# A change to a kernel

A Trainium2 kernel in raw Bass. Each change is traced through the code before it is run; then its result is given, and at the end why.

## The kernel

This version passes the check below. Parts that the changes do not touch are left out, as marked.

~~~python
from contextlib import ExitStack
import concourse.bass as bass
from concourse import mybir
P = 128
B, S, D, F = 4, 512, 256, 1024
H, DH = 16, 16
NT = S // P
ND = D // P
NF = F // P
A = 64
E16, E8 = 16, 8
GH = 4
NG = H // GH
HH = H // 2
UNITS = H * NT
QUADS = UNITS // GH
# ... lines 17 to 20 left out
PARTS_Q = 5
PARTS_K = 3
STACK = [(0, 2, 0, 0), (2, 3, 1, 0), (5, 3, 2, 0)]
# ... lines 24 to 37 left out
ATTENTIONS = [(0, 0), (1, 0), (2, 0), (0, 1), (3, 0), (1, 1), (2, 1), (3, 1)]
ATT = {sl: a for a, sl in enumerate(ATTENTIONS)}
ALL_UNITS = UNITS * len(ATTENTIONS)
BIASED = {a: n for n, a in enumerate(a for a, (_, l) in enumerate(ATTENTIONS) if l == 1)}
TURN_LAG = 2
ACT_LAG = 3
VEC_LAG = 3
SUM_AT = 9
VALUES_AT = 7 + 2
SPREAD_AT = 13
SPREAD_COPY_AT = 14
NORM_AT = 15
OUT_AT = NORM_AT - 2 * GH + 1
EVENTS = []
# ... lines 52 to 69 stand in the diff
    at(t + 1, "a", "feature_half", s, k)
def plan_qkv(t, s, l):
    at(t, "pe", "qk", s, l, 0)
    at(t, "pe", "qk", s, l, 1)
    at(t + 3, "pe", "qk", s, l, 2)
    at(t + 3, "pe", "qk", s, l, 3)
    for i in range(4):
        u = t + 1 + 3 * (i // 2)
        at(u, "a", "hi", s, l, i)
        at(u + 1, "v", "rest", s, l, i)
        at(u + 1, "a", "mid", s, l, i)
        at(u + 2, "v", "lo", s, l, i)
    at(t + 4, "pe", "v", s, l, 0)
    at(t + 6, "pe", "v", s, l, 1)
    at(t + 5, "v", "v", s, l, 0)
    at(t + 7, "v", "v", s, l, 1)
def plan_ffn(t, s, f):
    for j, (dt, da) in enumerate(zip((0, 0, 1, 2, 2, 4, 4, 4), (1, 1, 3, 3, 3, 5, 5, 5))):
        at(t + dt, "pe", "hidden", s, f, j)
        at(t + da, "a", "gelu", s, f, j)
    for i in range(NT):
        at(t + 6 + i, "pe", "ff_out", s, f, i)
    at(t + 8, "v", "ff_add", s, f, 0)
    at(t + 10, "v", "ff_add", s, f, 1)
def plan_out(t, s, l):
# ... lines 95 to 110 stand in the diff
    at(t + 2, "pe", "down", s)
    at(t + 2, "a", "down", s)
    at(t + 3, "pe", "expert", s)
    at(t + 3, "a", "expert", s)
# ... lines 115 to 148 stand in the diff
at(21, "pe", "setup")
at(22, "v", "setup_weights")
for _a, _stages in enumerate(BESIDE):
    if _a:
        plan_out(UNITS * _a + OUT_AT, *ATTENTIONS[_a - 1])
    for _t, _plan, _s in _stages:
        _plan(UNITS * _a + _t, _s)
LAST = max(e[0] for e in EVENTS)
FIRST = min(e[0] for e in EVENTS)
def dense_steps(engine):
    steps = {}
    for t, e, step, args in EVENTS:
        if e == engine:
            steps.setdefault(t, []).append((step, args))
    return steps
def order(engine, step, key):
    found = sorted(((t, n, key(args)) for n, (t, e, st, args) in enumerate(EVENTS) if e == engine and st == step),
                   key=lambda x: x[:2])
    out = {}
    for _, _, k in found:
        out.setdefault(k, len(out))
    return out
TURN = order("pe", "turn_tokens", lambda a: a)
NTH = {(s, k): sum(1 for x in TURN if x[1] == k and TURN[x] < n) for (s, k), n in TURN.items()}
FFN = order("pe", "hidden", lambda a: a[:2])
QKV = order("pe", "qk", lambda a: a[:2])
OUTP = order("pe", "project", lambda a: a[:2])
# ... lines 176 to 185 stand in the diff
        def sb(name, shape, dt=F32):
            return ctx.enter_context(nc.sbuf_tensor(name, shape, dt))
        def sem(name):
            return ctx.enter_context(nc.semaphore(name))
        ident = sb("ident", [P, P])
        causal = sb("causal", [P, P], BF16)
        identb = sb("identb", [P, P], BF16)
        wq = [sb(f"wq{l}", [P, ND, D]) for l in range(2)]
        wk = [sb(f"wk{l}", [P, ND, D]) for l in range(2)]
        wv = [sb(f"wv{l}", [P, ND, D]) for l in range(2)]
        wo = [sb(f"wo{l}", [P, NG, D]) for l in range(2)]
        bqk = [sb(f"bqk{l}", [P, 4]) for l in range(2)]
        bv = [sb(f"bv{l}", [P, D]) for l in range(2)]
        bo = [sb(f"bo{l}", [P, D]) for l in range(2)]
        b2 = [sb(f"b2_{l}", [P, D]) for l in range(2)]
        b1 = [sb(f"b1_{l}", [P, NF]) for l in range(3)]
# ... lines 202 to 208 left out
        exp_w = sb("exp_w", [A, A])
        exp_wt = sb("exp_wt", [A, A])
        exp_b = sb("exp_b", [A, 3])
        l2row = sb("l2row", [P, 3, D])
        ada = sb("ada", [P, 2 * D])
        gate = sb("gate", [P, B])
        idx = sb("idx", [1, 2 * B], I32)
        xy = [sb(f"xy{i}", [P, NT, D]) for i in range(B)]
# ... lines 217 to 219 left out
        qs = sb("qs", [P, H, S], BF16)
        ks = sb("ks", [P, H, S], BF16)
# ... lines 222 to 234 left out
        parts = [gT[:, 0:3, :].rearrange("p n t -> p (n t)").bitcast(BF16)[:, 3 * S * i:3 * S * (i + 1)]
# ... lines 236 to 239 left out
        stats = sb("stats", [P, NT, 6])
# ... lines 241 to 245 left out
        b_ada = scratch[0:B, 2, :]
        ada4 = scratch[0:B, 3, :]
        down_raw = scratch[0:A, 4, 0:D]
        up_raw = scratch[:, 4, D:D + ND * A].rearrange("p (c a) -> p c a", a=A)
        sin_t = scratch[:, 5, 0:96].rearrange("p (n b) -> p n b", b=B)
        tok_i = scratch[:, 5, 96:96 + B].bitcast(I32)
        freq = scratch[:, 5, 104:105]
        q_dram = nc.dram_tensor("q_parts", (H, PARTS_Q, DH, S), BF16).ap()
        k_dram = nc.dram_tensor("k_parts", (H, PARTS_K, DH, S), BF16).ap()
        ada_dram = nc.dram_tensor("ada_rows", (B, 2 * D), F32).ap()
        bank = [ctx.enter_context(nc.psum_tensor(f"bank{i}", [P, S], F32)) for i in range(8)]
        score_bank, turn_bank, ctx_bank, dense_bank = bank[0:2], bank[2:4], bank[4], bank[5:8]
        load_a = sem("load_a")
        load_b = sem("load_b")
        consts = sem("consts")
        setup_v = sem("setup_v")
        setup_p = sem("setup_p")
        setup_a = sem("setup_a")
# ... lines 264 to 270 stand in the diff
        w2_in = sem("w2_in")
        bias_in = [sem(f"bias_in{i}") for i in range(BIAS_RING)]
        masked = sem("masked")
        tok = [sem(f"tok{k}") for k in range(6)]
        t_psum = sem("t_psum")
        hT_a = sem("hT_a")
        hT_v = sem("hT_v")
        qk_psum = sem("qk_psum")
        v_psum = sem("v_psum")
        hi_done = sem("hi_done")
        rest_done = sem("rest_done")
        mid_done = sem("mid_done")
        lo_done = sem("lo_done")
        parts_out = [sem(f"parts_out{i}") for i in range(4)]
        stack_in = [sem(f"stack_in{i}") for i in range(2)]
        v_done = sem("v_done")
        s_psum = sem("s_psum")
# ... lines 288 to 305 left out
        ad_act = sem("ad_act")
# ... lines 307 to 311 left out
        def unit(U):
            a, u = divmod(U, UNITS)
            l = ATTENTIONS[a][1]
            g, t, j = u // (NT * GH), u // GH % NT, u % GH
            return a, l, g, t, j, GH * g + j, (t + 1) * P if l == 0 else S
        def bias_tile(U):
            return BIASED[U // UNITS] * QUADS + U % UNITS // GH
        def prob_of(U):
            _, l, _, _, j, _, n = unit(U)
            return prob[:, U % 3, 0:n] if l == 0 else bias[:, bias_tile(U) % BIAS_RING, j, :]
        def res_count(s, layer):
            name, n = {0: ("res_l0", 2), 2: ("res_l2", 1), 3: ("res_l3", 1)}[layer]
            total = 0
            for _, _, step, args in sorted((t, i, st, a) for i, (t, e, st, a) in enumerate(EVENTS)
                                           if e == "p" and st.startswith("res")):
                total += 2 if step == "res_l0" else 1
                if step == name and args[0] == s:
                    return total
        def load_bias(eng, n):
            a = [x for x in BIASED if BIASED[x] == n // QUADS][0]
            g, t = divmod(n % QUADS, NT)
            src = T["fside_Bx16xSxS_0"][ATTENTIONS[a][0], g * GH:(g + 1) * GH, t * P:(t + 1) * P, :]
            eng.dma_start(bias[:, n % BIAS_RING, :, :], src.rearrange("h p k -> p h k")).then_inc(bias_in[n % BIAS_RING], 16)
        @block.sync
        def _(sp):
            sp.dma_start(xy[0][:], T["x"][0].rearrange("(t p) d -> p t d", p=P)).then_inc(x_in[0], 16)
            sp.dma_start(norm_w[0][:, 0:2], T["L0_cond_gamma1"].rearrange("(c p) -> p c", p=P)).then_inc(load_a, 16)
            sp.dma_start(norm_w[0][:, 2:4], T["L0_cond_beta1"].rearrange("(c p) -> p c", p=P)).then_inc(load_a, 16)
            sp.dma_start(wq[0][:], T["L0_cond_Wq"].rearrange("(c p) n -> p c n", p=P)).then_inc(load_a, 16)
            sp.dma_start(wk[0][:], T["L0_cond_Wk"].rearrange("(c p) n -> p c n", p=P)).then_inc(load_a, 16)
            for c in range(2):
                sp.dma_start(bqk[0][:, 2 * c:2 * c + 1], T["L0_cond_bq"][c * P:(c + 1) * P].unsqueeze(1)).then_inc(load_a, 16)
                sp.dma_start(bqk[0][:, 2 * c + 1:2 * c + 2], T["L0_cond_bk"][c * P:(c + 1) * P].unsqueeze(1)).then_inc(load_a, 16)
            sp.dma_start(wv[0][:], T["L0_cond_Wv"].rearrange("(c p) n -> p c n", p=P)).then_inc(load_a, 16)
            sp.dma_start(bv[0][:], T["L0_cond_bv"].partition_broadcast(P)).then_inc(load_a, 16)
            sp.dma_start(idx[:, 0:B], T["itok_B_0_15"].unsqueeze(0)).then_inc(load_a, 16)
            sp.dma_start(idx[:, B:2 * B], T["itok_B_0_7"].unsqueeze(0)).then_inc(load_a, 16)
            for s in range(1, B):
                sp.dma_start(xy[s][:], T["x"][s].rearrange("(t p) d -> p t d", p=P)).then_inc(x_in[s], 16)
            def weights(n, w1_src, w2_src):
                if n:
                    sp.wait_ge(f1_psum, NF * n)
                sp.dma_start(w1[:], w1_src.rearrange("(c p) n -> p c n", p=P)).then_inc(w1_in, 16)
# ... lines 355 to 398 stand in the diff
                e8 = sp.value_load(idx[0:1, B + s:B + s + 1], min_val=0, max_val=E8 - 1)
                weights(FFN[s, 1], T["L2_cond_Wi"][bass.ds(e8, 1)].rearrange("a d f -> (a d) f"),
                        T["L2_cond_Wo"][bass.ds(e8, 1)].rearrange("a d f -> (a d) f"))
# ... lines 402 to 432 stand in the diff
        def _(pool):
            n_const = [0]
            def const(ins):
                n_const[0] += 1
                ins.then_inc(consts, 1)
                pool.wait_ge(consts, n_const[0])
            const(pool.memset(ident[:], 0.0))
            const(pool.affine_select(out=ident[:], in_=ident[:], compare_op=ALU.not_equal, fill=1.0, base=0,
                                     pattern=[[-1, P]], channel_multiplier=1))
            for l in range(2):
                const(pool.memset(wo[l][:], 0.0))
            assert n_const[0] == CONST_WO
            def late(dst, src):
                pool.dma_start(dst, src).then_inc(load_b, 16)
            late(tok_i, T["itok_B_34_63"].partition_broadcast(P))
# ... lines 448 to 457 left out
            assert n_const[0] == CONSTS
            late(w_ada, T["L3_cond_W_ada"].rearrange("(c p) n -> p c n", p=P))
            late(b_ada, T["L3_cond_b_ada"].partition_broadcast(B))
# ... lines 461 to 464 left out
            late(gate[:], T["condB_gatescore"].partition_broadcast(P))
            for l, name in enumerate(["L0", "L3"]):
                wo_rows = T[f"{name}_cond_Wo"].rearrange("(g j r) n -> j r g n", g=NG, j=GH)
                for j in range(GH):
                    late(wo[l][32 * j:32 * j + DH, :, :], wo_rows[j])
                late(bo[l][:], T[f"{name}_cond_bo"].partition_broadcast(P))
                late(b2[l][:], T[f"{name}_cond_b2"].partition_broadcast(P))
                late(b1[2 * l][:], T[f"{name}_cond_b1"].rearrange("(j p) -> p j", p=P))
# ... lines 473 to 476 left out
            late(ln1[:, 0, :], T["L1_cond_ln_gamma"].partition_broadcast(P))
            late(ln1[:, 1, :], T["L1_cond_ln_beta"].partition_broadcast(P))
# ... lines 479 to 484 left out
            late(bv[1][:], T["L3_cond_bv"].partition_broadcast(P))
# ... lines 486 to 489 left out
            pool.wait_ge(setup_p, 2)
            pool.tensor_scalar(bqk[1][:, 0:4:2], bqk[1][:, 0:4:2], 0.25, None, ALU.mult).then_inc(setup_p, 1)
            pool.wait_ge(setup_p, 3)
            pool.wait_ge(setup_v, SETUP_ADA)
            pool.dma_start(ada_dram, ada4).then_inc(ada_out, 16)
            pooled = [0]
            def res(ins):
                pooled[0] += 1
                ins.then_inc(res_pool, 1)
                pool.wait_ge(res_pool, pooled[0])
            def res_l0(s):
                pool.wait_ge(tok[1], NT * NTH[s, 1] + NT)
# ... lines 502 to 508 stand in the diff
                pool.wait_ge(tok[5], NT * NTH[s, 5] + NT)
                res(pool.tensor_tensor(xy[s][:], xy[s][:], b2[1][:].unsqueeze(1).broadcast_to([P, NT, D]), ALU.add))
            def mask_load(m):
                pool.dma_start(maskraw[:, m % 2, :],
                               T["mask_Bx1xSxS_bk0"][m // NT, 0, m % NT * P:(m % NT + 1) * P, :]).then_inc(mask_in[m % 2], 16)
            def mask_term(m):
                pool.wait_ge(mask_in[m % 2], 16 * (m // 2 + 1))
                pool.tensor_scalar(negmask[:, m % NT, :], maskraw[:, m % 2, :], NEG, None, ALU.mult).then_inc(mask_neg, 1)
                pool.wait_ge(mask_neg, m + 1)
                if m + 2 < NT * B:
                    mask_load(m + 2)
            def mask_quad(n):
# ... lines 521 to 527 left out
            steps, do = dense_steps("p"), {"res_l0": res_l0, "res_l2": res_l2, "res_l3": res_l3}
            for U in range(FIRST, LAST + 1):
                V = U + MASK_AHEAD
                if 0 <= V < ALL_UNITS and V // UNITS in BIASED and V % GH == 0:
                    n, s = bias_tile(V), ATTENTIONS[V // UNITS][0]
# ... lines 533 to 535 left out
                for step, args in steps.get(U, []):
                    do[step](*args)
        @block.scalar
        def _(act):
# ... lines 540 to 549 left out
                                   accum_out=rsum[:, U % ROW_RING:U % ROW_RING + 1]).then_inc(p_done, 1)
            def copy(U):
                a, l, g, t, j, hd, n = unit(U)
                act.wait_ge(pt_psum, U + 1)
                if U >= PT_RING:
                    act.wait_ge(ctx_psum, (U - PT_RING) // GH + 1)
                act.activation(pT[:, U % PT_RING, 0:n // P, :],
                               turn_bank[U % 2][:, 0:n].rearrange("p (k q) -> p k q", q=P),
                               ACT.Identity).then_inc(pt_a, 1)
                if U % GH == GH - 1 and a in BIASED and bias_tile(U) + BIAS_RING < BIAS_TILES:
                    load_bias(act, bias_tile(U) + BIAS_RING)
            def spread_copy(p):
                act.wait_ge(spread_psum, p + 1)
# ... lines 563 to 568 stand in the diff
                if w is None:
                    act.activation(hT[:, 0, :], dense_bank[0][:], ACT.Identity).then_inc(hT_a, 1)
                else:
                    act.activation(hT[:, 0, :], dense_bank[0][:], ACT.Identity, scale=norm_w[w][:, 0:1],
                                   bias=norm_w[w][:, 2:3]).then_inc(hT_a, 1)
            def hi(s, l, i):
                a = ATT[s, l]
                act.wait_ge(qk_psum, 4 * a + i + 1)
                n = PARTS_K if i % 2 else PARTS_Q
                if i >= 2:
                    act.wait_ge(parts_out[i - 2], 16 * n * (a + 1))
                elif a:
                    act.wait_ge(parts_out[i + 2], 16 * n * a)
                act.activation(parts[i % 2][:, 0, :], dense_bank[QK_BANK[i]][:], ACT.Identity,
                               bias=bqk[l][:, i:i + 1]).then_inc(hi_done, 1)
            def mid(s, l, i):
                act.wait_ge(rest_done, 4 * ATT[s, l] + i + 1)
                act.activation(parts[i % 2][:, 1, :], rest[i % 2], ACT.Identity).then_inc(mid_done, 1)
            def gelu(s, f, j):
                n = FFN[s, f]
                if j == 0:
# ... lines 590 to 596 stand in the diff
            def down(s):
                act.wait_ge(ad_psum, 5 * D2[s] + 2)
                act.activation(aT, dense_bank[0][0:A, :], ACT.Gelu, bias=down_b[:]).then_inc(ad_act, 1)
            def expert(s):
                act.wait_ge(ad_psum, 5 * D2[s] + 3)
                act.wait_ge(ad_wt, 2 * D2[s] + 2)
                act.activation(eT[0:A, :], dense_bank[1][0:A, :], ACT.Identity, bias=exp_b[:, 2:3]).then_inc(ad_act, 1)
            def store(s):
                act.wait_ge(ff_done, 2 * FFN[s, 2] + 2)
                act.dma_start(out[s].rearrange("(t p) d -> p t d", p=P), xy[s][:]).then_inc(stored, 16)
            def setup_sin():
                act.wait_ge(setup_v, SETUP_ANGLES)
                act.activation(sin_t[:, 14:16, :], sin_t[:, 12:14, :], ACT.Sin).then_inc(setup_a, 1)
# ... lines 610 to 616 stand in the diff
            for U in range(FIRST, max(LAST + 1, ALL_UNITS + NORM_AT)):
                V = U - ACT_LAG
                if 0 <= V < ALL_UNITS and V % 2 == 1:
                    copy(V)
                if 0 <= U < ALL_UNITS:
                    exponentials(U)
                V = U - SPREAD_COPY_AT
                if 0 <= V < ALL_UNITS and V % (2 * GH) == 0:
                    spread_copy(V // (2 * GH))
                if U == 16:
                    act.wait_ge(load_b, 16 * LOADS_B)
                    act.wait_ge(setup_p, 3)
                for step, args in steps.get(U, []):
                    do[step](*args)
            act.wait_ge(stored, 16 * B)
        @block.vector
        def _(v):
# ... lines 634 to 644 left out
            def setup_scale():
# ... lines 646 to 648 left out
                assert n_setup[0] == SETUP_SCALE
            def setup_angles():
# ... lines 651 to 667 left out
                assert n_setup[0] == SETUP_ANGLES
            def setup_silu():
# ... lines 670 to 673 left out
                assert n_setup[0] == SETUP_SILU
            def setup_weights():
                v.wait_ge(setup_t, 3)
                step(v.tensor_tensor(ada4, dense_bank[0][0:B, :], b_ada, ALU.add))
                step(v.tensor_scalar(ada4[:, 0:D], ada4[:, 0:D], 1.0, None, ALU.add))
                assert n_setup[0] == SETUP_ADA
                step(v.tensor_copy(down_t[:], dense_bank[1][:, 0:ND * A].rearrange("p (c a) -> p c a", a=A)))
                step(v.tensor_copy(up_t[0:A, :], dense_bank[2][0:A, 0:D]))
                assert n_setup[0] == SETUP_V
            def state(s, k):
                return x1 if k == 1 else xy[s]
            def stats_of(s, k, i):
                if k == 0:
                    v.wait_ge(x_in[s], 16)
                for t in (2 * i, 2 * i + 1):
                    count[0] += 1
                    v.bn_stats(stats[:, t, :], state(s, k)[:, t, :]).then_inc(vec, 1)
            def rsqrt(s, k, i):
                var, bits, guess, sq = nwt[:, 0, :], nwt[:, 1, :], rstd[:], nwt[:, 2, :]
                if i == 0:
                    v.wait_ge(vec, count[0])
                    for t in range(NT):
                        count[0] += 1
                        v.bn_aggr(mv[:, t, :], stats[:, t, :]).then_inc(vec, 1)
                    v.wait_ge(vec, count[0])
# ... lines 699 to 705 stand in the diff
            def norm_rows(k):
                return {3: (ln1[:, 0, :], ln1[:, 1, :]), 4: (l2row[:, 1, :], l2row[:, 2, :]),
                        5: (ada[:, 0:D], ada[:, D:2 * D])}[k]
            def apply(s, k, i):
                if k in (0, 1, 6):
                    for t in (2 * i, 2 * i + 1):
                        v.tensor_scalar(h[:, t, :], state(s, k)[:, t, :], mv[:, t, 0:1], rstd[:, t:t + 1],
                                        ALU.subtract, ALU.mult).then_inc(tok[min(k, 5)], 1)
# ... lines 714 to 720 stand in the diff
                                               op0=ALU.subtract, op1=ALU.mult).then_inc(vec, 1)
            def apply_late(s, k, i):
                y = xy[s]
                v.wait_ge(vec, count[0])
                for t in (2 * i, 2 * i + 1):
                    ins = v.scalar_tensor_tensor(out=y[:, t, :], in0=y[:, t, :], scalar=rstd[:, t:t + 1],
                                                 in1=norm_rows(k)[1], op0=ALU.mult, op1=ALU.add)
                    if k == 4:
                        count[0] += 1
                        ins.then_inc(vec, 1)
                    else:
                        ins.then_inc(tok[3 if k == 3 else 4], 1)
                if k == 4:
                    v.wait_ge(vec, count[0])
            def feature_half(s, k):
                v.wait_ge(t_psum, TURN[s, k] + 1)
                w = {0: 0, 1: 1, 5: 2}.get(k)
                if w is None:
                    v.tensor_copy(hT[:, 1, :], dense_bank[1][:]).then_inc(hT_v, 1)
                else:
                    v.tensor_scalar(hT[:, 1, :], dense_bank[1][:], norm_w[w][:, 1:2], norm_w[w][:, 3:4],
                                    ALU.mult, ALU.add).then_inc(hT_v, 1)
            def rest_of(s, l, i):
                v.wait_ge(hi_done, 4 * ATT[s, l] + i + 1)
                v.scalar_tensor_tensor(out=rest[i % 2], in0=dense_bank[QK_BANK[i]][:], scalar=bqk[l][:, i:i + 1],
                                       in1=parts[i % 2][:, 0, :], op0=ALU.add, op1=ALU.subtract).then_inc(rest_done, 1)
            def lo(s, l, i):
                v.wait_ge(mid_done, 4 * ATT[s, l] + i + 1)
                v.tensor_tensor(parts[i % 2][:, 2, :], rest[i % 2], parts[i % 2][:, 1, :],
                                ALU.subtract).then_inc(lo_done, 1)
            def values_out(s, l, i):
                a = ATT[s, l]
# ... lines 753 to 755 left out
                for t in (2 * i, 2 * i + 1):
                    v.tensor_tensor(va[a % 2][:, t, :, 0:DH],
                                    dense_bank[V_BANK[i]][:, (t % 2) * D:(t % 2 + 1) * D].rearrange("p (h d) -> p h d", d=DH),
                                    bv[l][:].rearrange("p (h d) -> p h d", d=DH), ALU.add).then_inc(v_done, 1)
            def pairs(psum):
                return psum[:].rearrange("p (t d) -> p t d", d=D)
            def residual(s, l, i):
                v.wait_ge(wo_psum, 2 * ATT[s, l] + i + 1)
                tt = slice(2 * i, 2 * i + 2)
# ... lines 765 to 768 left out
                v.wait_ge(wo_done, 2 * ATT[s, l] + i + 1)
            def ff_add(s, f, i):
                n, tt = FFN[s, f], slice(2 * i, 2 * i + 2)
                if i == 0:
                    v.wait_ge(res_pool, res_count(s, (0, 2, 3)[f]))
                v.wait_ge(f2_psum, 2 * n + i + 1)
                psum = pairs(dense_bank[FF_OUT_BANK[i]])
                dst = xy[s] if f else x1
                v.tensor_tensor(dst[:, tt, :], psum, dst[:, tt, :], ALU.add).then_inc(ff_done, 1)
                v.wait_ge(ff_done, 2 * n + i + 1)
                if f == 0:
                    for t in (2 * i, 2 * i + 1):
                        v.scalar_tensor_tensor(out=xy[s][:, t, :], in0=x1[:, t, :], scalar=gate[:, s:s + 1],
                                               in1=xy[s][:, t, :], op0=ALU.mult, op1=ALU.add).then_inc(tok[2], 1)
                        v.wait_ge(tok[2], NT * NTH[s, 2] + t + 1)
# ... lines 784 to 790 stand in the diff
                tt = slice(2 * i, 2 * i + 2)
                link(v.tensor_tensor(xy[s][:, tt, :], pairs(dense_bank[UP_BANK[i]]), xy[s][:, tt, :], ALU.add))
            def maxima(U):
                a, l, g, t, j, hd, n = unit(U)
                m = mrow[:, U % ROW_RING:U % ROW_RING + 1]
                if l == 0:
                    v.wait_ge(s_psum, U + 1)
                    v.tensor_reduce(m, score_bank[U % 2][:, 0:n], AX_X, ALU.max, negate=True).then_inc(max_done, 1)
                else:
                    if j == 0:
                        v.wait_ge(masked, bias_tile(U) + 1)
                    v.wait_ge(s_psum, U + 1)
# ... lines 803 to 827 left out
            do = {"stats": stats_of, "rsqrt": rsqrt, "apply": apply, "apply_late": apply_late,
                  "feature_half": feature_half, "rest": rest_of, "lo": lo, "v": values_out, "residual": residual,
                  "ff_add": ff_add, "expert": expert, "up_add": up_add, "setup_angles": setup_angles,
                  "setup_silu": setup_silu, "setup_weights": setup_weights}
            setup_scale()
            for U in range(FIRST, max(LAST + 1, ALL_UNITS + NORM_AT + 1)):
# ... lines 834 to 846 left out
                for name, args in steps.get(U, []):
                    do[name](*args)
        @block.tensor
        def _(pe):
            def dense_banks_free(upto):
# ... lines 852 to 857 left out
                if upto["turn"]:
                    pe.wait_ge(hT_a, upto["turn"])
                    pe.wait_ge(hT_v, upto["turn"])
# ... lines 861 to 870 left out
            def hT_ready(s, k):
                pe.wait_ge(hT_a, TURN[s, k] + 1)
                pe.wait_ge(hT_v, TURN[s, k] + 1)
            def qk(s, l, i):
# ... lines 875 to 878 left out
                if i == 3:
                    pe.wait_ge(rest_done, 4 * ATT[s, l] + 1)
# ... lines 881 to 884 left out
            def v_rows(s, l, i):
                pe.wait_ge(rest_done, 4 * ATT[s, l] + i + 2)
# ... lines 887 to 893 left out
            def project(s, l, i):
                if i == 0:
                    dense_banks_free(issued)
                    pe.wait_ge(ctx_norm, QUADS // 2 * (ATT[s, l] + 1))
# ... lines 898 to 913 left out
                                   start=c == 0, stop=c == ND - 1)
                mm.then_inc(f1_psum, 1)
            def ff_out(s, f, t):
                n = FFN[s, f]
                if t == 0:
                    pe.wait_ge(w2_in, 16 * (n + 1))
                for j in range(NF):
                    if t == 0 and j in (0, 6, 7):
                        pe.wait_ge(g_done, NF * n + max(6, j + 1))
                    mm = pe.matmul(dense_bank[FF_OUT_BANK[t // 2]][:, (t % 2) * D:(t % 2 + 1) * D],
                                   gT[:, j, t * P:(t + 1) * P], w2[:, j, :], start=j == 0, stop=j == NF - 1)
                if t % 2:
                    mm.then_inc(f2_psum, 1)
# ... lines 927 to 933 stand in the diff
                hT_ready(s, 2)
                if not D2[s]:
                    pe.wait_ge(setup_v, SETUP_V)
                for c in range(ND):
                    mm = pe.matmul(dense_bank[0][0:A, :], down_t[:, c, :], hT[:, c, :], start=c == 0, stop=c == ND - 1)
                mm.then_inc(ad_psum, 1)
            def expert(s):
                pe.wait_ge(ad_act, 2 * D2[s] + 1)
                pe.wait_ge(ad_wt, 2 * D2[s] + 1)
                pe.matmul(dense_bank[1][0:A, :], exp_wt[:], aT, start=True, stop=True).then_inc(ad_psum, 1)
            def up(s):
                pe.wait_ge(ad_act, 2 * D2[s] + 2)
# ... lines 946 to 950 left out
            def setup():
# ... lines 952 to 954 left out
                for c in range(ND):
                    mm = pe.matmul(dense_bank[0][0:B, :], sin_t[:, 22 + c, :], w_ada[:, c, :], start=c == 0, stop=c == ND - 1)
# ... lines 957 to 963 left out
            def scores(U):
                a, l, g, t, j, hd, n = unit(U)
                if U % (UNITS // 2) == 0:
                    pe.wait_ge(stack_in[hd // HH], 96 * (a + 1))
                if U >= 2:
                    pe.wait_ge(p_done if unit(U - 2)[1] == 0 else max_done, U - 1)
                mm = pe.matmul(score_bank[U % 2][:, 0:n], qs[:, hd, t * P:(t + 1) * P], ks[:, hd, 0:n],
# ... lines 971 to 973 left out
                mm.then_inc(s_psum, 1)
# ... lines 975 to 986 left out
            def values(w):
                a, l, g, t, _, _, n = unit(GH * w)
# ... lines 989 to 1006 left out
            do = {"turn_tokens": turn_tokens, "qk": qk, "v": v_rows, "project": project, "hidden": hidden,
                  "ff_out": ff_out, "turn_expert": turn_expert, "down": down, "expert": expert, "up": up, "setup": setup}
# ... lines 1009 to 1011 left out
            for U in range(FIRST, max(LAST + 1, ALL_UNITS + NORM_AT + 1)):
# ... lines 1013 to 1025 left out
                for step, args in steps.get(U, []):
                    do[step](*args)
# ... lines 1028 to 1041 left out
_NAMES += ["L0_cond_" + n for n in "Wq bq Wk bk Wv bv Wo bo W1 b1 W2 b2 gamma1 beta1 gamma2 beta2".split()]
_NAMES += ["L1_cond_" + n for n in "down_W down_b up_W up_b expert_W expert_b domain_emb ln_gamma ln_beta".split()]
_NAMES += ["L2_cond_" + n for n in "Wi bi Wo bo gamma beta".split()]
_NAMES += ["L3_cond_" + n for n in "W_ada b_ada Wq bq Wk bk Wv bv Wo bo W1 b1 W2 b2 g2 beta2".split()]
def kernel(**inputs):
# ... lines 1047 to 1055 left out
    T = {n: nc.dram_tensor("in_" + n, a.shape, mybir.dt.from_np(a.dtype), kind="ExternalInput").ap()
         for n, a in arrays.items()}
    out = nc.dram_tensor("out_0", (B, S, D), F32, kind="ExternalOutput").ap()
# ... lines 1059 to 1061 left out
~~~

## The check

Each version is built for the chip and then run in the instruction-level simulator with its race detector on. The run must end, and the outputs must be finite and agree with the reference within bounds. A version can fail by a data race, a semaphore race, a deadlock, NaN or inf, wrong values, a read of memory that it has not written, or a refusal by the build. The simulator fills memory that was never written with NaN and refuses most reads of bytes that still belong to an earlier tile. The race detector takes semaphore waits and drains, with what follows from them, as order. Queue order serves between TensorE's matmuls and transposes, except in the row-tile case below; on another engine it does not order a compute instruction's write after an earlier compute instruction's read, whatever the distance. It also counts as data races, when nothing orders them, two engines on one PSUM bank and 32-partition quadrant, reads included; two matmuls from different row tiles of one tiling mode into one bank and quadrant; and two Pool instructions in which different Q7 cores both read or both write the same 16 partitions, the cores being counted from each operand's start partition. A wait on an engine's compute instruction covers its earlier compute instructions. Most reads of SBUF or PSUM bytes last written under another tensor's name are refused, padding included.

## Change 1, to the kernel above

~~~diff
--- before.py
+++ after.py
@@ -52,18 +52,20 @@
 def at(tick, engine, step, *args):
     EVENTS.append((tick, engine, step, args))
 def plan_norm(t, s, k):
-    at(t, "v", "stats", s, k, 0)
-    at(t, "v", "stats", s, k, 1)
-    at(t + 1, "v", "rsqrt", s, k, 0)
-    at(t + 2, "v", "rsqrt", s, k, 1)
-    if k in (3, 4, 5):
-        at(t + 1, "v", "apply", s, k, 0)
-        at(t + 2, "v", "apply", s, k, 1)
-        at(t + 3, "v", "apply_late", s, k, 0)
-        at(t + 3, "v", "apply_late", s, k, 1)
-    else:
-        at(t + 3, "v", "apply", s, k, 0)
-        at(t + 3, "v", "apply", s, k, 1)
+    for i in range(2):
+        at(t + i, "v", "stats", s, k, i)
+    for i in range(3):
+        at(t + 2 + i, "v", "rsqrt", s, k, i)
+    for i in range(2):
+        if k in (3, 4, 5):
+            at(t + 3 + i, "v", "apply", s, k, i)
+            at(t + 5 + i, "v", "apply_late", s, k, i)
+        else:
+            at(t + 5, "v", "apply", s, k, i)
+    if k == 1:
+        at(t + 6, "p", "res_l0", s)
+    if k == 6:
+        at(t + 6, "p", "res_l3", s)
 def plan_turn(t, s, k):
     at(t, "pe", "turn_tokens", s, k)
     at(t + 1, "v", "feature_half", s, k)
@@ -95,16 +97,13 @@
     for i in range(2):
         at(t + i, "pe", "project", s, l, i)
         at(t + i + 1, "v", "residual", s, l, i)
-def plan_qkv0(t, s):
-    plan_norm(t, s, 0)
-    plan_turn(t + 4, s, 0)
-    plan_qkv(t + 6, s, 0)
-def plan_block0(t, s):
-    plan_norm(t, s, 1)
-    at(t + 3, "p", "res_l0", s)
-    plan_turn(t + 4, s, 1)
-    plan_ffn(t + 6, s, 0)
-    t += 17
+def qkv0(t, s):
+    plan_turn(t, s, 0)
+    plan_qkv(t + 2, s, 0)
+def block0(t, s):
+    plan_turn(t, s, 1)
+    plan_ffn(t + 2, s, 0)
+    t += 13
     at(t, "pe", "turn_expert", s)
     plan_turn(t, s, 2)
     at(t + 1, "v", "expert", s)
@@ -115,34 +114,37 @@
     at(t + 4, "pe", "up", s)
     at(t + 4, "v", "up_add", s, 0)
     at(t + 5, "v", "up_add", s, 1)
-def plan_block2(t, s):
-    plan_norm(t, s, 3)
-    plan_turn(t + 4, s, 3)
-    at(t + 5, "p", "res_l2", s)
-    plan_ffn(t + 6, s, 1)
-    plan_norm(t + 17, s, 4)
-def plan_qkv3(t, s):
-    plan_norm(t, s, 5)
-    plan_turn(t + 4, s, 4)
-    plan_qkv(t + 6, s, 1)
-def plan_block3(t, s):
-    plan_norm(t, s, 6)
-    at(t + 3, "p", "res_l3", s)
-    plan_turn(t + 4, s, 5)
-    plan_ffn(t + 6, s, 2)
-    at(t + 17, "a", "store", s)
+def block2(t, s):
+    plan_turn(t, s, 3)
+    at(t + 1, "p", "res_l2", s)
+    plan_ffn(t + 2, s, 1)
+def qkv3(t, s):
+    plan_turn(t, s, 4)
+    plan_qkv(t + 2, s, 1)
+def block3(t, s):
+    plan_turn(t, s, 5)
+    plan_ffn(t + 2, s, 2)
+    at(t + 13, "a", "store", s)
+def norm(k):
+    return lambda t, s: plan_norm(t, s, k)
+STACKS_AT = [(-2, -1)] + [(-28, 4)] * 6 + [(-12, 4)]
 BESIDE = [
-    [(4, plan_qkv0, 1)],
-    [(11, plan_block0, 0), (36, plan_qkv0, 2)],
-    [(11, plan_block2, 0), (32, plan_qkv3, 0), (46, plan_block0, 1)],
-    [(11, plan_block2, 1), (38, plan_qkv0, 3)],
-    [(11, plan_block3, 0), (29, plan_qkv3, 1), (44, plan_block0, 2)],
-    [(11, plan_block2, 2), (32, plan_qkv3, 2), (46, plan_block0, 3)],
-    [(11, plan_block2, 3), (32, plan_qkv3, 3), (46, plan_block3, 1)],
-    [(11, plan_block3, 2)],
-    [(11, plan_block3, 3)],
+    [(0, norm(0), 1), (6, qkv0, 1), (24, norm(0), 2)],
+    [(11, qkv0, 2), (11, norm(1), 0), (21, block0, 0), (40, norm(3), 0), (47, block2, 0), (60, norm(4), 0)],
+    [(3, norm(5), 0), (11, qkv3, 0), (12, norm(1), 1), (21, block0, 1), (40, norm(3), 1), (47, block2, 1),
+     (60, norm(0), 3)],
+    [(11, qkv0, 3), (12, norm(1), 2), (21, block0, 2), (22, norm(4), 1), (29, norm(5), 1), (40, norm(3), 2)],
+    [(11, qkv3, 1), (12, norm(6), 0), (21, block2, 2), (34, block3, 0), (34, norm(4), 2), (41, norm(5), 2)],
+    [(11, qkv3, 2), (12, norm(1), 3), (21, block0, 3), (40, norm(3), 3)],
+    [(11, block2, 3), (12, norm(6), 1), (24, block3, 1), (24, norm(4), 3), (31, norm(5), 3), (38, qkv3, 3)],
+    [(11, norm(6), 2), (17, block3, 2)],
+    [(11, norm(6), 3), (17, block3, 3)],
 ]
-plan_qkv0(-14, 0)
+for _a, (_s, _l) in enumerate(ATTENTIONS):
+    for _c, _t in enumerate(STACKS_AT[_a]):
+        at(UNITS * _a + _t, "a", "stack", _s, _l, _c)
+plan_norm(-16, 0, 0)
+qkv0(-10, 0)
 at(0, "v", "setup_angles")
 at(0, "a", "setup_sin")
 at(20, "v", "setup_silu")
@@ -176,10 +178,11 @@
 QKV_BEFORE = {sf: sum(1 for t, e, st, a in EVENTS if e == "pe" and st == "qk" and a[2] == 0 and t < t0)
               for t0, sf in sorted((t, a[:2]) for t, e, st, a in EVENTS if e == "pe" and st == "hidden" and a[2] == 0)}
 D2 = order("pe", "down", lambda a: a[0])
-assert QKV == ATT and OUTP == ATT
+assert QKV == ATT and OUTP == ATT and all(D2[s] == s for s in range(B))
 LOADS_A = 12
 LOADS_B = 9 + 2 * 7 + 6 + 3 + 4 + 1
-PAR = 8
+EXPERT_LOADS = 3
+ROW_LOADS = 5
 BIAS_TILES = QUADS * len(BIASED)
 def build(nc, T, out):
     with ExitStack() as ctx:
@@ -264,7 +267,8 @@
         setup_t = sem("setup_t")
         ada_out = sem("ada_out")
         x_in = [sem(f"x_in{s}") for s in range(B)]
-        par_in = sem("par_in")
+        expert_in = sem("expert_in")
+        rows_in = sem("rows_in")
         mask_in = [sem(f"mask_in{i}") for i in range(2)]
         mask_neg = sem("mask_neg")
         w1_in = sem("w1_in")
@@ -355,44 +359,36 @@
                 if n:
                     sp.wait_ge(f2_psum, 2 * n)
                 sp.dma_start(w2[:], w2_src.rearrange("(c p) n -> p c n", p=P)).then_inc(w2_in, 16)
-            def stacks(s, l):
+            def parts_to_dram(s, l):
                 a = ATT[s, l]
-                for c in range(2):
+                for i in range(4):
+                    c, is_k = i // 2, i % 2
                     hs = slice(c * HH, (c + 1) * HH)
                     if a:
                         sp.wait_ge(stack_in[c], 96 * a)
-                    for i in (2 * c, 2 * c + 1):
-                        sp.wait_ge(lo_done, 4 * a + i + 1)
-                        dram, n = (k_dram, PARTS_K) if i % 2 else (q_dram, PARTS_Q)
-                        for j in range(n):
-                            sp.dma_start(dram[hs, j].rearrange("h d t -> h (d t)"),
-                                         parts[i % 2][:, j % 3, :]).then_inc(parts_out[i], 16)
-                    sp.wait_ge(parts_out[2 * c], 16 * PARTS_Q * (a + 1))
-                    sp.wait_ge(parts_out[2 * c + 1], 16 * PARTS_K * (a + 1))
-                    if a:
-                        sp.wait_ge(s_psum, UNITS * (a - 1) + UNITS // 2 * (c + 1))
-                    for r, k, q0, k0 in STACK:
-                        rows = slice(r * DH, (r + k) * DH)
-                        sp.dma_start(qs[rows, hs, :],
-                                     q_dram[hs, q0:q0 + k].rearrange("h p d t -> (p d) h t")).then_inc(stack_in[c], 16)
-                        sp.dma_start(ks[rows, hs, :],
-                                     k_dram[hs, k0:k0 + k].rearrange("h p d t -> (p d) h t")).then_inc(stack_in[c], 16)
-            def picked(s):
-                if D2[s]:
-                    last = [x for x in D2 if D2[x] == D2[s] - 1][0]
-                    sp.wait_ge(hT_a, TURN[last, 4] + 1)
-                    sp.wait_ge(hT_v, TURN[last, 4] + 1)
+                    sp.wait_ge(lo_done, 4 * a + i + 1)
+                    dram, n = (k_dram, PARTS_K) if is_k else (q_dram, PARTS_Q)
+                    for j in range(n):
+                        sp.dma_start(dram[hs, j].rearrange("h d t -> h (d t)"),
+                                     parts[i % 2][:, j % 3, :]).then_inc(parts_out[i], 16)
+            def expert(s):
+                if s:
+                    sp.wait_ge(ad_act, 2 * s)
                 e16 = sp.value_load(idx[0:1, s:s + 1], min_val=0, max_val=E16 - 1)
+                sp.dma_start(exp_w[:], T["L1_cond_expert_W"][bass.ds(e16, 1)].rearrange("a o i -> (a o) i")).then_inc(expert_in, 16)
+                sp.dma_start(exp_b[:, 0:1], T["L1_cond_expert_b"][bass.ds(e16, 1)].rearrange("a o -> o a")).then_inc(expert_in, 16)
+                sp.dma_start(exp_b[:, 1:2], T["L1_cond_domain_emb"][bass.ds(e16, 1)].rearrange("a o -> o a")).then_inc(expert_in, 16)
+            def rows(s):
+                if s:
+                    sp.wait_ge(hT_a, TURN[s - 1, 4] + 1)
+                    sp.wait_ge(hT_v, TURN[s - 1, 4] + 1)
+                else:
+                    sp.wait_ge(ada_out, 16)
                 e8 = sp.value_load(idx[0:1, B + s:B + s + 1], min_val=0, max_val=E8 - 1)
-                sp.dma_start(exp_w[:], T["L1_cond_expert_W"][bass.ds(e16, 1)].rearrange("a o i -> (a o) i")).then_inc(par_in, 16)
-                sp.dma_start(exp_b[:, 0:1], T["L1_cond_expert_b"][bass.ds(e16, 1)].rearrange("a o -> o a")).then_inc(par_in, 16)
-                sp.dma_start(exp_b[:, 1:2], T["L1_cond_domain_emb"][bass.ds(e16, 1)].rearrange("a o -> o a")).then_inc(par_in, 16)
-                sp.dma_start(b1[1][:], T["L2_cond_bi"][bass.ds(e8, 1)].rearrange("a (j p) -> p (a j)", p=P)).then_inc(par_in, 16)
+                sp.dma_start(b1[1][:], T["L2_cond_bi"][bass.ds(e8, 1)].rearrange("a (j p) -> p (a j)", p=P)).then_inc(rows_in, 16)
                 for j, name in enumerate(["L2_cond_bo", "L2_cond_gamma", "L2_cond_beta"]):
-                    sp.dma_start(l2row[:, j, :], T[name][bass.ds(e8, 1)].rearrange("a d -> (a d)").partition_broadcast(P)).then_inc(par_in, 16)
-                if not D2[s]:
-                    sp.wait_ge(ada_out, 16)
-                sp.dma_start(ada[:], ada_dram[s].partition_broadcast(P)).then_inc(par_in, 16)
+                    sp.dma_start(l2row[:, j, :], T[name][bass.ds(e8, 1)].rearrange("a d -> (a d)").partition_broadcast(P)).then_inc(rows_in, 16)
+                sp.dma_start(ada[:], ada_dram[s].partition_broadcast(P)).then_inc(rows_in, 16)
             def layer_0(s):
                 weights(FFN[s, 0], T["L0_cond_W1"], T["L0_cond_W2"])
             def layer_2(s):
@@ -402,31 +398,35 @@
             def layer_3(s):
                 weights(FFN[s, 2], T["L3_cond_W1"], T["L3_cond_W2"])
             sp.wait_ge(load_a, 16 * LOADS_A)
-            stacks(0, 0)
+            parts_to_dram(0, 0)
             layer_0(0)
-            stacks(1, 0)
-            picked(0)
+            expert(0)
+            parts_to_dram(1, 0)
+            rows(0)
             sp.wait_ge(setup_v, SETUP_V)
             for n in range(BIAS_RING):
                 load_bias(sp, n)
+            parts_to_dram(2, 0)
             layer_2(0)
-            stacks(2, 0)
+            expert(1)
             layer_0(1)
-            picked(1)
-            stacks(0, 1)
+            rows(1)
+            parts_to_dram(0, 1)
             layer_2(1)
+            expert(2)
+            layer_0(2)
+            parts_to_dram(3, 0)
+            layer_2(2)
+            expert(3)
+            rows(2)
+            parts_to_dram(1, 1)
             layer_3(0)
-            stacks(3, 0)
-            layer_0(2)
-            picked(2)
-            stacks(1, 1)
-            layer_2(2)
             layer_0(3)
-            picked(3)
-            stacks(2, 1)
+            rows(3)
+            parts_to_dram(2, 1)
             layer_2(3)
             layer_3(1)
-            stacks(3, 1)
+            parts_to_dram(3, 1)
             layer_3(2)
             layer_3(3)
         @block.gpsimd
@@ -502,7 +502,7 @@
                 res(pool.tensor_tensor(x1[:], x1[:], xy[s][:], ALU.subtract))
                 res(pool.tensor_tensor(x1[:], x1[:], b2[0][:].unsqueeze(1).broadcast_to([P, NT, D]), ALU.add))
             def res_l2(s):
-                pool.wait_ge(par_in, 16 * PAR * (D2[s] + 1))
+                pool.wait_ge(rows_in, 16 * ROW_LOADS * (s + 1))
                 pool.wait_ge(t_psum, TURN[s, 3] + 1)
                 res(pool.tensor_tensor(xy[s][:], xy[s][:], l2row[:, 0:1, :].broadcast_to([P, NT, D]), ALU.add))
             def res_l3(s):
@@ -563,6 +563,18 @@
                 if p:
                     act.wait_ge(ctx_norm, p)
                 act.activation(spread[:], ctx_bank[:, 2 * P:4 * P], ACT.Identity).then_inc(spread_done, 1)
+            def stack(s, l, c):
+                a, hs = ATT[s, l], slice(c * HH, (c + 1) * HH)
+                act.wait_ge(parts_out[2 * c], 16 * PARTS_Q * (a + 1))
+                act.wait_ge(parts_out[2 * c + 1], 16 * PARTS_K * (a + 1))
+                if a:
+                    act.wait_ge(s_psum, UNITS * (a - 1) + UNITS // 2 * (c + 1))
+                for r, k, q0, k0 in STACK:
+                    rows = slice(r * DH, (r + k) * DH)
+                    act.dma_start(qs[rows, hs, :],
+                                  q_dram[hs, q0:q0 + k].rearrange("h p d t -> (p d) h t")).then_inc(stack_in[c], 16)
+                    act.dma_start(ks[rows, hs, :],
+                                  k_dram[hs, k0:k0 + k].rearrange("h p d t -> (p d) h t")).then_inc(stack_in[c], 16)
             def feature_half(s, k):
                 act.wait_ge(t_psum, TURN[s, k] + 1)
                 w = {0: 0, 1: 1, 5: 2}.get(k)
@@ -590,7 +602,7 @@
                     for i in (2, 3):
                         act.wait_ge(parts_out[i], 16 * (PARTS_K if i % 2 else PARTS_Q) * QKV_BEFORE[s, f])
                 if f == 1 and j == 0:
-                    act.wait_ge(par_in, 16 * PAR * (D2[s] + 1))
+                    act.wait_ge(rows_in, 16 * ROW_LOADS * (s + 1))
                 act.wait_ge(f1_psum, NF * n + j + 1)
                 act.activation(gT[:, j, :], dense_bank[FF_BANK[j]][:], ACT.Gelu_apprx_sigmoid if f == 2 else ACT.Gelu,
                                bias=b1[f][:, j:j + 1]).then_inc(g_done, 1)
@@ -610,7 +622,7 @@
                 act.wait_ge(setup_a, 1)
                 act.activation(sin_t[:, 16:18, :], sin_t[:, 14:16, :], ACT.Exp, scale=-1.0).then_inc(setup_a, 1)
             steps = dense_steps("a")
-            do = {"feature_half": feature_half, "hi": hi, "mid": mid, "gelu": gelu, "down": down, "expert": expert,
+            do = {"feature_half": feature_half, "stack": stack, "hi": hi, "mid": mid, "gelu": gelu, "down": down, "expert": expert,
                   "store": store, "setup_sin": setup_sin}
             act.wait_ge(load_a, 16 * LOADS_A)
             act.wait_ge(setup_v, SETUP_SCALE)
@@ -699,7 +711,7 @@
                     link(v.tensor_scalar(var, mv[:, :, 1], 1e-12 if k == 4 else 1e-5, None, ALU.add))
                     link(v.tensor_scalar(bits.bitcast(I32), var.bitcast(I32), 1, None, ALU.logical_shift_right))
                     link(v.tensor_scalar(guess.bitcast(I32), bits.bitcast(I32), -1.0, RSQRT_MAGIC, ALU.mult, ALU.add))
-                for _ in range(1 + i):
+                for _ in range((0, 2, 1)[i]):
                     link(v.tensor_tensor(sq, guess, guess, ALU.mult))
                     link(v.scalar_tensor_tensor(out=bits, in0=sq, scalar=-0.5, in1=var, op0=ALU.mult, op1=ALU.mult))
                     link(v.scalar_tensor_tensor(out=guess, in0=bits, scalar=1.5, in1=guess, op0=ALU.add, op1=ALU.mult))
@@ -714,7 +726,7 @@
                 else:
                     y = xy[s]
                     if k == 4:
-                        v.wait_ge(par_in, 16 * PAR * (D2[s] + 1))
+                        v.wait_ge(rows_in, 16 * ROW_LOADS * (s + 1))
                     for t in (2 * i, 2 * i + 1):
                         count[0] += 1
                         v.scalar_tensor_tensor(out=y[:, t, :], in0=y[:, t, :], scalar=mv[:, t, 0:1], in1=norm_rows(k)[0],
@@ -784,7 +796,7 @@
             def expert(s):
                 v.wait_ge(ad_psum, 5 * D2[s] + 1)
                 v.tensor_copy(exp_wt[:], dense_bank[2][0:A, 0:A]).then_inc(ad_wt, 1)
-                v.wait_ge(par_in, 16 * PAR * (D2[s] + 1))
+                v.wait_ge(expert_in, 16 * EXPERT_LOADS * (s + 1))
                 v.tensor_tensor(exp_b[:, 2:3], exp_b[:, 0:1], exp_b[:, 1:2], ALU.add).then_inc(ad_wt, 1)
             def up_add(s, i):
                 v.wait_ge(ad_psum, 5 * D2[s] + 4 + i)
@@ -927,7 +939,7 @@
                 if t == NT - 1:
                     issued["ffn"] += 1
             def turn_expert(s):
-                pe.wait_ge(par_in, 16 * PAR * (D2[s] + 1))
+                pe.wait_ge(expert_in, 16 * EXPERT_LOADS * (s + 1))
                 pe.wait_ge(ff_done, 2 * FFN[s, 0] + 2)
                 pe.transpose(dense_bank[2][0:A, 0:A], exp_w[:], ident[0:A, 0:A]).then_inc(ad_psum, 1)
             def down(s):
~~~

### Trace

1. The hunks in order.
- plan_norm: stats split over t, t+1; rsqrt in three parts at t+2..t+4; apply at t+3, t+4 (k 3, 4, 5) with apply_late at t+5, t+6, or both applies at t+5; res_l0/res_l3 at t+6 on Pool. Touches stats, mv, nwt, rstd, h.
- Plans split into norm, qkv0, block0 and so on; BESIDE rewritten and STACKS_AT added; new "a" step "stack".
- Assert on D2; PAR becomes EXPERT_LOADS = 3 and ROW_LOADS = 5; par_in becomes expert_in and rows_in.
- SP: stacks becomes parts_to_dram (writes only), picked becomes expert and rows; the call list is reordered.
- Pool res_l2, ACT gelu, DVE apply and expert, PE turn_expert: new semaphores.
- ACT stack: loads of qs and ks.
- rsqrt iterations: (0, 2, 1)[i].

2. Load counts. expert issues exp_w and two exp_b columns, 3. rows issues b1[1], three l2row rows, ada, 5. Sum 8 equals the old PAR. Thresholds 48(s+1) and 80(s+1) match when calls run s = 0, 1, 2, 3: expert 0,1,2,3 and rows 0,1,2,3 in the list. Closed.

3. Does rsqrt keep its result? Old: i=0 ran 1 iteration, i=1 ran 2, total 3. New: 0 + 2 + 1 = 3. i=0 still aggregates after v.wait_ge(vec, count[0]). For k in (3,4,5), apply i=0 at t+3 reads mv, not rstd, and increments count along with vec, while rsqrt part 1 is also at t+3. Its link steps count as well; the order in the event list at t+3 is rsqrt 1 first, then apply 0. At t+4: rsqrt 2, apply 1. At t+5 apply_late waits vec to count[0]. Good. For others, apply at t+5 reads rstd after part 2 at t+4; link's body is left out, but in the earlier form apply also followed the last iteration at a later step with no printed wait, so link evidently waits after each. For k 0/1/6 the norm's last lines are untouched.

4. Can two norms interleave over the shared stats, mv and rstd? A norm occupies t..t+6. List absolute ticks a*64 + t (UNITS = 64). Block 0: norm0(1) 0..5, norm0(2) 24..29. Block 1: norm1(0) 11, norm3 40, norm4 60..66. Block 2 begins at 128: norm5(0) 3 -> 131. The norm4 ends at 64+66 = 130. Free. Block 2: 3, 12, 40, 60(k=0, s=3) -> 60..65. Block 3: 12, 22, 29, 40: 22..28 then 29. Block 4: 12, 34..40, 41. Block 5: 12, 40. Block 6: 12, 24..30, 31. No overlap.

5. h is shared between norm and turn_tokens, so a norm's apply must follow the turn of the prior one. Block 0: norm0(1) apply at 5, qkv0(1) turn at 6; norm0(2) apply at 29, turn in block 1 at 11 (tick 75). Block 1: norm1(0) at 11 applies at 16, turn of qkv0(2) at 11. Order in DVE needs h free: the guard in apply. Does apply wait t_psum before overwriting h? The printed apply for k in (0,1,6) has no wait for t_psum. apply's printed body is whole: "if k in (0, 1, 6): for t ... v.tensor_scalar(h[...])". So the WAR on h against PE's transpose must come from elsewhere on DVE: feature_half waits t_psum >= TURN+1 and sits at turn tick + 1. For turn at 75, feature_half at 76 on DVE precedes apply at 80. Closed for that pair.

6. The other pairs. norm1(0) writes h at 80; block0(0) at 21 turns 85, DVE feature_half 86. Next h writer: block 2's norm1(1) at 12 -> apply 145. Turns with k=2,3,4 read x/xy instead (h has only k 0,1,6 writers; turn k indices 0,1,5 read h). Block 2: norm1(1) apply 145, turn 149; norm0(3) at 60 -> apply 193 after feature_half 150. Block 3 (192): qkv0(3) at 11 turns 203, half 204; norm1(2) at 12 applies 209. turn 213. Block 4 (256): norm6(0) 268 applies 273; block3 at 34 turns 290. Block 5 (320): norm1(3) 332 applies 337, turn 341. Block 6 (384): norm6(1) 396 applies 401, turn 408. Block 7: 459 -> 464, turn 465. Block 8: the same at 523, 528, 529. All free; setup reads nothing here.

7. x1 has one copy: block0 spans norm1 to ff_add and up. norm1(s) stats read x1 written by residual (plan_out at 64a + OUT_AT; OUT_AT = 15 - 8 + 1 = 8, residuals at 9, 10). norm1(0) stats begin at 75, after 74. It changes x1 for the sample at tick +10 in blocks 1, 2, 3, 5. Attention 0 ends block 1 start (sample 0), 1 in block 2 (sample 1), 2 in block 3 (sample 2), index 4 in block 5 (sample 3), and index 3 (0,1) in block 4, 5 (1,1) in block 6, 6 in 7, 7 in 8. norm k=1 and 6 match these. Block0 of block 1: t=85, ffn 87, ff_add at 95, 97, before the next residual at 137. Good. res_l0 at norm t+6: waits tok[1] for NTH[s,1]; it overwrites x1 after h is made. Pool res_l0 precedes FFN ff_add's res_count; order of res on Pool: all sorted by tick, and res_count sorts likewise on (t, i). Pool steps are executed in steps order for the same tick, consistent.

8. The res_l2 at block2 +1 waits t_psum for turn (s,3), and ff_add for f=1 waits res_count. Block 1 block2(0) at 47: turn 111, res_l2 112, ff_add 121, 123; norm4(0) at 124 stats. Good. Block 3: norm4(1) at 22 (214), after block2(1) at 128+47 = 175..187. Good. block2(2) at 256+21 = 277, ff_add 287, norm4(2) at 290. block2(3) at 384+11 = 395, ff_adds 403, 405; norm4(3) at 408. Good. norm3(s) after up_add: block0(1) t=149, +13 = 162, up_add +5 = 167; norm3 at 168. Good; block0(3) 341+13+5 = 359, norm3 360.

9. The hT users: turn reuse is guarded on PE in left-out lines, on dense banks. Dense bank conflicts: groups at overlapping ticks? Block 2: qkv3(0) at 11 -> 139, turn 139, qkv 141..148; block0 turn 149. v at 148 on DVE. Fine. Block 3: qkv0(3) 203..212, block0(2) 213. Block 4: qkv3(1) 267..276, block2(2) 277..289, block3(0) 290. FFN runs to t+2+10 = +12, and the next starts at +13. Block 6: block2(3) 395..407, block3(1) 408..420, qkv3(3) 422. Block 1: qkv0(2) 75..84, project at 72, 73. block0(0) 85 to 103, block2(0) 111. Fine.

10. rows(s) guard on l2row, b1[1] and ada: waits hT of turn (s-1, 4), i.e. after norm5(s-1), whose DVE reads precede. b1[1] readers: gelu of layer 2 (s-1), earlier on ACT than feature_half(s-1, 4). l2row row 0 by Pool res_l2(s-1): covered by ff_add. rows(1) waits turn (0,4) at 139; consumer res_l2(1) at 176. rows(2) waits turn (1,4) at 267; consumer res_l2(2) at 278, gelu at 279; rows(3) waits (2,4) at 331.

11. expert(s) guard: ad_act >= 2s. ad_act gets two per sample (down, expert), so both of s-1. exp_w read by turn_expert before; exp_b[:,0:1] read by DVE before ad_wt, exp_b[:,2:3] by ACT after. Closed.

12. Does SP order deadlock? Walk: parts(0,0), layer_0(0), expert(0), parts(1,0): lo 1 at about tick 8..15, needs stack_in 96 of attention 0. rows(0) waits ada_out; setup_v; biases; parts(2,0) waits lo_done 12 (tick 77+) and stack_in[c] 192 from ACT stack(1,0) at 36, 68. layer_2(0): f1_psum 8 and f2_psum 2 from FFN 0, done 95ish; used at 113. expert(1) waits ad_act 2 at 101; layer_0(1) waits FFN 1 (layer 2 of sample 0, ~121); used 151. rows(1) waits turn at 139; parts(0,1) lo from 141; stack(0,1): index 3, at 192-28 = 164, needs it. layer_0(1) at 123 before. layer_2(1) waits FFN 2 (151..161), used 177; parts(0,1)'s stack_in wait 96*3 from stack index 2, ticks 100 and 132. Good. expert(2) waits ad_act 4 at 165; layer_0(2) FFN 3 done 187, used 215; parts(3,0) lo at 205, waits stack_in index 3 (164, 196). 

13. FFN order on PE: s0f0, s0f1, s1f0, s1f1, s2f0, s2f1 (279), s0f2 (292), s3f0 (343), s3f1 (397), s1f2 (410), s2f2, s3f2. SP: layer_0(0), layer_2(0), layer_0(1), layer_2(1), layer_0(2), layer_2(2), layer_3(0), layer_0(3), layer_2(3), layer_3(1), layer_3(2), layer_3(3). Same. After layer_2(2) (waits FFN 4 ended ~225): expert(3) ad_act 6 at 229; rows(2) turn 267; parts(1,1) lo 269+, stack_in index 4 at 228, 260; layer_3(0) waits FFN 5 f1 ~283, used 292. parts(1,1) ends at lo ~275: ok. layer_0(3) after FFN 6; rows(3) turn (2,4) 331; parts(2,1) 333; layer_2(3) FFN 7 ~355; layer_3(1) waits FFN 8 (397..407); parts(3,1) after, lo at 424+, stack index 7 at 448-12 = 436. Fine.

14. ACT stack waits: parts_out by SP, s_psum half of the previous attention. stack(·, a) c=0 at 64a-28 needs s_psum 64(a-1)+32 = scores through unit 64a-33: issued by then. c=1 at 64a+4 needs s_psum 64a; scores of unit 64a+32 await it. Attention 0 at -2, -1: lo at ticks -8+3.. -2 on DVE; hi(·,2) at -4 waits parts_out[0]. Fine. The scores of unit 64a wait stack_in[0], 64a-28 on ACT.

15. Is qs overwrite ordered? s_psum is an increment by PE scores, so reads finished. The q_dram rewrite waits stack_in 96a; STACK has 3 rows times 2 = 6 DMAs = 96. Is ACT's later stack_in increment racing earlier waiters? Stack a's DMAs need s_psum of the prior attention's scores, which waited for 96a; SP's wait of 96a in parts for attention a: stack a needs parts_out of a, issued after it. Ordered.

16. parts_out reuse: hi(i>=2) waits parts_out[i-2], otherwise parts_out[i+2]. The parts live in gT[:,0:3], aliased with the FFN; gelu waits parts_out by QKV_BEFORE, unchanged. Conversely hi for the next qkv overwrites gT after ff_out reads: hi waits qk_psum, whose PE instruction follows ff_out. mid and lo follow hi. Does the gelu's rest alias matter? rest's storage is left out; DVE lo finished before parts_out through SP's lo_done.

17. parts_out semaphore race: parts_to_dram for attention a+1 increments parts_out[i] while ACT waits on it for a in stack. hi(s,l,0) of a+1 waits only parts_out[2], not stack(a). In qkv0(2) (tick 77+) stack(1,0) runs at 36 and 68; SP's increments for attention 2 come after stack_in[c] >= 96·2, for that c, thus after the ACT wait. Closed. hi_done ordering per i holds too: hi i=0 for a+1 waits parts_out[2] for a.

18. va ring: values for attention a at a % 2; values_out of a+1 and a+2: attention 2's v at 80..84 writes va[0], used by attention 0 through unit 63 at ~tick 72+; values_out has left-out waits. Attention 3 v at 144, 148: attention 1 ended unit 127, context ~ tick 135. Attention 4 at 208: attention 2 ended 191+. Attention 5 at 272, attention 6 at 336, attention 7 at 429. All past.

19. store: block3 +13; ff_add at +10, +12. The stack wait at U with ACT feature order: norm0(3) x_in only. setup_weights at tick 22 uses dense banks 0..2: qkv0(1) ran 6..15. Fine; sample 2's norm0 at 24 in block 0 writes h, where earlier it ran at 36, also before; setup at 21/22 precedes.

20. ada_dram wait moved: rows(0) waits ada_out before its loads; Pool writes after setup_v SETUP_ADA at tick 22, while SP has not been asked for parts(2,0) until tick 77. Pool's earlier waits need late loads only. Closed.

21. Forecast: no printed line yields a fault. The riskiest new access is the ACT load of qs/ks over the previous attention's operands, closed by `act.wait_ge(s_psum, UNITS * (a - 1) + UNITS // 2 * (c + 1))`, with SP's stack_in wait closing the DRAM reuse. The version should pass.

Verdict before the run: it passes the check (chance of passing: 77 in 100).

### Result

The version passed the check.

## Why change 1 passed

A near version deadlocked:

~~~text
DeadlockException: Deadlock detected!
simulate(): machine quiescent with 27 timeline(s) still parked — deadlock:
  Core 0: SP waits for PE, PE waits for ACT, ACT waits for SP.
  Core 0: SP is stuck at I-208 (DMACopy, kernel.py:376): s_psum (Sem145) is 90 and must be >= 96. PE I-8867 (Matmult, kernel.py:979) would add 1, but comes 5 instructions after I-8860, where PE is stuck; 421 more instructions would add to it.
  Core 0: PE is stuck at I-8860 (Matmult, kernel.py:919): g_done (Sem159) is 0 and must be >= 1. ACT I-1542 (Activation, kernel.py:601) would add 1, but comes 2 instructions aft
~~~

From that version to this one (the hunks that bear on the fault; 2 others are left out):

~~~diff
--- before.py
+++ after.py
@@ -128,4 +128,5 @@
 def norm(k):
     return lambda t, s: plan_norm(t, s, k)
+STACKS_AT = [(-2, -1)] + [(-28, 4)] * 6 + [(-12, 4)]
 BESIDE = [
     [(0, norm(0), 1), (6, qkv0, 1), (24, norm(0), 2)],
@@ -140,4 +141,7 @@
     [(11, norm(6), 3), (17, block3, 3)],
 ]
+for _a, (_s, _l) in enumerate(ATTENTIONS):
+    for _c, _t in enumerate(STACKS_AT[_a]):
+        at(UNITS * _a + _t, "a", "stack", _s, _l, _c)
 plan_norm(-16, 0, 0)
 qkv0(-10, 0)
@@ -356,26 +360,16 @@
                     sp.wait_ge(f2_psum, 2 * n)
                 sp.dma_start(w2[:], w2_src.rearrange("(c p) n -> p c n", p=P)).then_inc(w2_in, 16)
-            def stacks(s, l):
+            def parts_to_dram(s, l):
                 a = ATT[s, l]
-                for c in range(2):
+                for i in range(4):
+                    c, is_k = i // 2, i % 2
                     hs = slice(c * HH, (c + 1) * HH)
                     if a:
                         sp.wait_ge(stack_in[c], 96 * a)
-                    for i in (2 * c, 2 * c + 1):
-                        sp.wait_ge(lo_done, 4 * a + i + 1)
-                        dram, n = (k_dram, PARTS_K) if i % 2 else (q_dram, PARTS_Q)
-                        for j in range(n):
-                            sp.dma_start(dram[hs, j].rearrange("h d t -> h (d t)"),
-                                         parts[i % 2][:, j % 3, :]).then_inc(parts_out[i], 16)
-                    sp.wait_ge(parts_out[2 * c], 16 * PARTS_Q * (a + 1))
-                    sp.wait_ge(parts_out[2 * c + 1], 16 * PARTS_K * (a + 1))
-                    if a:
-                        sp.wait_ge(s_psum, UNITS * (a - 1) + UNITS // 2 * (c + 1))
-                    for r, k, q0, k0 in STACK:
-                        rows = slice(r * DH, (r + k) * DH)
-                        sp.dma_start(qs[rows, hs, :],
-                                     q_dram[hs, q0:q0 + k].rearrange("h p d t -> (p d) h t")).then_inc(stack_in[c], 16)
-                        sp.dma_start(ks[rows, hs, :],
-                                     k_dram[hs, k0:k0 + k].rearrange("h p d t -> (p d) h t")).then_inc(stack_in[c], 16)
+                    sp.wait_ge(lo_done, 4 * a + i + 1)
+                    dram, n = (k_dram, PARTS_K) if is_k else (q_dram, PARTS_Q)
+                    for j in range(n):
+                        sp.dma_start(dram[hs, j].rearrange("h d t -> h (d t)"),
+                                     parts[i % 2][:, j % 3, :]).then_inc(parts_out[i], 16)
             def expert(s):
                 if s:
@@ -570,4 +564,16 @@
                     act.wait_ge(ctx_norm, p)
                 act.activation(spread[:], ctx_bank[:, 2 * P:4 * P], ACT.Identity).then_inc(spread_done, 1)
+            def stack(s, l, c):
+                a, hs = ATT[s, l], slice(c * HH, (c + 1) * HH)
+                act.wait_ge(parts_out[2 * c], 16 * PARTS_Q * (a + 1))
+                act.wait_ge(parts_out[2 * c + 1], 16 * PARTS_K * (a + 1))
+                if a:
+                    act.wait_ge(s_psum, UNITS * (a - 1) + UNITS // 2 * (c + 1))
+                for r, k, q0, k0 in STACK:
+                    rows = slice(r * DH, (r + k) * DH)
+                    act.dma_start(qs[rows, hs, :],
+                                  q_dram[hs, q0:q0 + k].rearrange("h p d t -> (p d) h t")).then_inc(stack_in[c], 16)
+                    act.dma_start(ks[rows, hs, :],
+                                  k_dram[hs, k0:k0 + k].rearrange("h p d t -> (p d) h t")).then_inc(stack_in[c], 16)
             def feature_half(s, k):
                 act.wait_ge(t_psum, TURN[s, k] + 1)
~~~

The riskiest place is the FFN's reuse of `parts`, which lies in `gT`. `gelu` at j == 0 waits for `parts_out[2]` and `parts_out[3]` by `QKV_BEFORE`. FFN (0,0) starts at tick 87, after the first qk of attentions 0, 1 and 2 (the last at 77), so the count is 3 and SP must have sent quarters 2 and 3 of (2,0).

In the near version `stacks(2, 0)` sent quarters 0 and 1, then waited on SP for `s_psum`: 64·1 + 32 = 96, the printed number. Quarters 2 and 3 came later on that queue. PE stood at 90 behind a `g_done` wait, `g_done` needed the gelu, and ACT waited for SP. The message does not name ACT's semaphore; `parts_out` is likely.

In this version `parts_to_dram` has no `s_psum` wait and sends all four quarters. That wait moved to `stack` on ACT, at 128 - 28 = 100 for (2,0) c = 0, after the gelus at 88 to 92. SP's remaining `sp.wait_ge(stack_in[c], 96 * a)` is met by the stacks of (1,0), at 36 and 68.

The kernel before the change had the same `s_psum` wait on SP. There FFN (0,0) started at 81 and the qk of (2,0) at 106, so its count was 2. The rule is in-order issue plus the code's waits; the message shows it.

On a chip. No chip run of this version is shown, and a pass in the simulator leaves that open.

The trace in hindsight. Steps 12 to 14 decided it: SP's order, and `s_psum` waits on ACT behind the scores they need. Step 16 only named the gelu's `parts_out` wait and never ran its count of 3, so the cycle that matters was not traced.

False values:
- Step 8, "ff_adds 403, 405": 405 and 407.
- Step 10, "gelu at 279": 280.
- Step 12, "lo from 141" and "lo at 205": 144 and 208.
- Step 13, "lo 269+", "parts(2,1) 333" and "lo at 424+": the first lo is at 272, 336 and 427.
- Step 18, "80..84", "144, 148", "208", "272", "336": first v at 82, 146, 210, 274, 338.
- Step 19, "earlier it ran at 36, also before": it stood in block 1, so tick 100, after the setup.

None alters the outcome. Steps 3, 9, 16 and 18 leaned on left-out lines; the pass settles them for the simulator.

To carry over. When work scheduled earlier raises a counted wait (here `QKV_BEFORE` from 2 to 3), check that the queue which must satisfy it does not first block on progress that lies behind that same wait.
